# A change to a kernel

A Trainium2 kernel in Tile for eight cores. Each change is traced through the code before it is run; then its result is given, and at the end why.

## The inputs

From the reference program:

~~~python
kernel_name = 'mk_hybrid_d1_jaxref_r8_c8e238'
~~~

The reference program's inputs, by name, type and shape, before any split over the cores:

~~~text
L0_attn_a_x: bfloat16 [4, 512, 256]
L0_attn_a_W_Q: bfloat16 [16, 256, 128]
L0_attn_a_W_K: bfloat16 [16, 256, 128]
L0_attn_a_W_V: bfloat16 [16, 256, 128]
L0_attn_a_W_O: bfloat16 [16, 128, 256]
L0_attn_a_b_Q: bfloat16 [16, 128]
L0_attn_a_b_K: bfloat16 [16, 128]
L0_attn_a_b_V: bfloat16 [16, 128]
L0_attn_a_b_O: bfloat16 [256]
L0_attn_b_Wqa: bfloat16 [256, 64]
L0_attn_b_Wqb: bfloat16 [64, 3072]
L0_attn_b_Wkva: bfloat16 [256, 128]
L0_attn_b_Wkvb: bfloat16 [64, 4096]
L0_attn_b_Wout: bfloat16 [2048, 256]
L0_ffn_conv_w: bfloat16 [256, 2]
L0_ffn_Wq: bfloat16 [256, 128]
L0_ffn_Wk: bfloat16 [256, 128]
L0_ffn_Wv: bfloat16 [256, 256]
L0_ffn_Wg: bfloat16 [256, 256]
L0_ffn_router_w: bfloat16 [16, 16, 2]
L0_ffn_Wout: bfloat16 [256, 256]
~~~

## The kernel

This version passes the check below. Parts that the changes do not touch are left out, as marked.

~~~python
import contextlib
import numpy as np
import ml_dtypes
import concourse.bass as bass
from concourse.libnrt import CoreAddress, get_dma_mask_from_physical, logical_to_physical_core_id
from concourse import mybir
F32 = mybir.dt.float32
BF = mybir.dt.bfloat16
I32 = mybir.dt.int32
AF = mybir.ActivationFunctionType
ALU = mybir.AluOpType
AX = mybir.AxisListType
GROUP = [list(range(8))]
EPS = 1e-5
LO, HI = 1e-25, 1e20
GUARD = mybir.ALL_ENGINES
def eight_engines(mask):
    out, n = 0, 0
    for b in reversed(range(16)):
        if mask >> b & 1 and n < 8:
            out, n = out | 1 << b, n + 1
    assert n == 8
    return out
# ... lines 24 to 67 left out
    st = np.zeros((128, 2, 4, 64), np.float32)
# ... lines 69 to 83 left out
    st = np.concatenate([st, st], axis=3)
# ... lines 85 to 90 left out
def kernel(tc, ins, outs):
    nc = tc.nc
    A = lambda n: ins["L0_attn_a_" + n]
    B = lambda n: ins["L0_attn_b_" + n]
# ... lines 95 to 115 left out
    ):
        def bank(shape, dt=F32):
            return pp.tile(shape, dt, name="bank", tag="bank")
# ... lines 119 to 121 left out
        mhalf = cp.tile([128, 2], F32, name="mhalf")
        nc.gpsimd.memset(mhalf[:], -0.5)
        warm = cp.tile([1, 1], F32, name="warm")
        nc.gpsimd.memset(warm[:], 0.0)
        x_p = ap.tile([128, 4, 256], BF, name="x_p")
# ... lines 127 to 129 left out
        idf = cp.tile([128, 128], F32, name="idf")
        idb = cp.tile([128, 128], BF, name="idb")
        wq = ap.tile([128, 8, 2, 128], BF, name="wq", tag="wq")
        wk = ap.tile([128, 8, 2, 128], BF, name="wk", tag="wk")
        wv = ap.tile([128, 8, 2, 128], BF, name="wv", tag="wv")
        wo = ap.tile([128, 8, 256], BF, name="wo")
        nc.gpsimd.dma_start(out=idb[:], in_=t_idb[:, :])
        def load_w(w, n, h0, eng=nc.sync):
            eng.dma_start(out=w[:, h0:h0 + 4], in_=A(n)[h0:h0 + 4].rearrange("h (p c) e -> p h c e", c=2))
        b8 = ap.tile([8, 3, 128], BF, name="b8")
        nc.scalar.activation(warm[:], warm[:], AF.Exp)
        sel = ap.tile([128, 1], F32, name="sel")
# ... lines 142 to 148 left out
        dmask = ap.tile([128, 128], F32, name="dmask")
# ... lines 150 to 154 left out
        bo_b = ap.tile([128, 256], BF, name="bo_b")
        nc.sync.dma_start(out=bo_b[:], in_=A("b_O")[None, :].broadcast_to((128, 256)))
        ones_f = cp.tile([128, 1], F32, name="ones_f")
        nc.gpsimd.memset(ones_f[:], 1.0)
        def guard(rc, n):
            ok = sp.tile([128, n], F32, name="g_ok", tag="g_ok")
            cnt = sp.tile([128, 1], F32, name="g_cnt", tag="g_cnt")
            nc.vector.tensor_scalar(ok[:], rc, LO, None, ALU.is_ge)
            nc.vector.scalar_tensor_tensor(ok[:], rc, HI, ok[:], ALU.is_le, ALU.mult)
            nc.vector.tensor_reduce(cnt[:], ok[:], AX.X, ALU.add)
            return cnt
        def guard_flag(cnt, n):
            flag = sp.tile([1, 1], I32, name="g_flag", tag="g_flag")
            ps = bank([1, 1])
            nc.tensor.matmul(ps[:], lhsT=ones_f[:], rhs=cnt[:], start=True, stop=True)
            nc.vector.tensor_scalar(flag[:], ps[:], 128.0 * n, None, ALU.is_lt)
            return flag
        def keep_warm(after, n):
            sh = after.shape
            ps = bank([128, 512])
            v = after if after.dtype == BF else after.bitcast(BF)[:, 1::2]
            w = v.shape[-1]
            rhs = v if w >= 512 else v.unsqueeze(1).broadcast_to((sh[0], 512 // w, w))
            if w > 512:
                rhs = v[:, 0:512]
            for _ in range(n):
                nc.tensor.matmul(ps[:], lhsT=idb[:sh[0]], rhs=rhs, start=True, stop=True)
        eps_t = cp.tile([128, 1], F32, name="eps_t")
        nc.gpsimd.memset(eps_t[:], EPS)
        def layernorm(x3, xn3, P, n, after):
            s6 = sp.tile([P, n, 6], F32, name="s6", tag="s6")
            mv = sp.tile([P, n, 2], F32, name="mv", tag="mv")
            rs = sp.tile([P, n], F32, name="rs", tag="rs")
            sd = sp.tile([P, n], F32, name="sd", tag="sd")
# ... lines 189 to 195 left out
            for t in range(n):
                nc.vector.tensor_scalar(xn3[:, t], x3[:, t], mv[:, t, 0:1], rs[:, t:t + 1], ALU.subtract, ALU.mult)
        def load_sqrt(after):
            nc.scalar.activation(warm[:], after, AF.Sqrt, scale=0.0)
        s6 = ap.tile([128, 4, 6], F32, name="a_s6")
        mv = ap.tile([128, 4, 2], F32, name="a_mv")
        ve = ap.tile([128, 4], F32, name="a_ve")
        rs = ap.tile([128, 4], F32, name="a_rs")
        rsc = ap.tile([128, 4], F32, name="a_rsc")
        xT = ap.tile([128, 2, 512], BF, name="xT")
        nc.vector.memset(xT[:, 0], 0.0)
        wth = cp.tile([128, 2, 4, 128], BF, name="wth")
        wtl = cp.tile([128, 2, 4, 128], BF, name="wtl")
# ... lines 209 to 226 left out
        mt = ap.tile([128, 4, 4, 32], BF, name="mt")
# ... lines 228 to 236 left out
        mr = ap.tile([128, 512], BF, name="mr")
        nc.vector.tensor_copy(mr[:], psm[:])
        rsB = ap.tile([128, 512], F32, name="rsB")
        CS = {}
        def rstd_pe():
            CS["r"] = ps = bank([128, 512])
            for t in range(4):
                nc.tensor.matmul(ps[:, 128 * t:128 * t + 128], lhsT=rs[:, t:t + 1].broadcast_to((128, 128)), rhs=idf[:], start=True, stop=True)
        def rstd_dve():
            nc.vector.tensor_copy(rsB[:], CS.pop("r")[:])
        ones = ap.tile([128, 128], BF, name="ones")
        nc.gpsimd.memset(ones[:], 1.0)
        cs = ap.tile([128, 3, 8, 128], BF, name="cs")
        cs_hi = {}
        def colsum_pe(n, h0, h1):
            CS[n, h0] = ps = bank([128, 4, 128])
            first = n is None
            for i, w in enumerate((wq, wk) if first else ((wq, wk, wv)[n],)):
                for c in range(2):
                    nc.tensor.matmul(ps[:, i:i + h1 - h0], lhsT=ones[:], rhs=w[:, h0:h1, c], start=(c == 0), stop=(c == 1))
        def colsum_act(n, h0, h1):
            k = 2 if n is None else h1 - h0
            CS["hi", n, h0] = hi = wp.tile([128, 4, 128], BF, name="cs_hi")
            nc.scalar.copy(hi[:, 0:k], CS[n, h0][:, 0:k])
        def colsum_dve(n, h0, h1):
            k = 2 if n is None else h1 - h0
            dst = cs[:, 0:2, 0] if n is None else cs[:, n, h0:h1]
            nc.vector.scalar_tensor_tensor(dst, CS.pop(("hi", n, h0))[:, 0:k], sel[:, 0:1], CS.pop((n, h0))[:, 0:k], ALU.mult, ALU.add)
        def colsum(n, h0, h1):
            for f in (colsum_pe, colsum_act, colsum_dve):
                f(n, h0, h1)
        bT = cp.tile([128, 3, 8], F32, name="bT")
        bvT = ap.tile([128, 8], BF, name="bvT")
        def biases_pe():
            CS["b"] = psb = bank([128, 3, 8], BF)
            for n in range(3):
                nc.tensor.transpose(psb[:, n], b8[:, n], idb[:8, :8])
        def biases_dve():
            psb = CS.pop("b")
            nc.vector.tensor_copy(bT[:], psb[:])
            nc.vector.tensor_copy(bvT[:], psb[:, 2])
        vh = ap.tile([128, 4, 8, 129], BF, name="vh")
        vl = ap.tile([128, 4, 8, 129], BF, name="vl")
        nc.gpsimd.memset(vl[:, :, :, 128:129], 0.0)
        nc.gpsimd.memset(vh[:, :, :, 128:129], 1.0)
        QK = {}
        def qk_main(h):
            QK[h] = pss = [bank([128, 512]), bank([128, 512])]
            for n, w in enumerate((wq, wk)):
                for c in range(2):
                    nc.tensor.matmul(pss[n][:], lhsT=w[:, h, c], rhs=xT[:, c], start=(c == 0), stop=False)
        def qk_mean(h):
            for n in range(2):
                g = slice(32 * n, 32 * n + 3)
                nc.tensor.matmul(QK[h][n][:], lhsT=cs[g, n, h], rhs=mr[g], start=False, stop=True)
            QK["t", h] = [wp.tile([128, 512], F32, name="qf")] + [wp.tile([128, 512], BF, name=nm) for nm in ("qh", "ql", "kh", "kl")]
        def qk_out(h, which):
            pss, (qf, qh, ql, kh, kl) = QK[h], QK["t", h]
            if which == "qf":
                nc.vector.tensor_tensor(qf[:], pss[0][:], rsB[:], ALU.mult)
            elif which == "kh":
                nc.scalar.copy(kh[:], pss[1][:])
            elif which == "qh":
                nc.scalar.activation(qh[:], qf[:], AF.Identity, bias=bT[:, 0, h:h + 1])
            elif which == "kl":
                nc.vector.tensor_tensor(kl[:], pss[1][:], kh[:], ALU.subtract)
            else:
                nc.vector.scalar_tensor_tensor(ql[:], qf[:], bT[:, 0, h:h + 1], qh[:], ALU.add, ALU.subtract)
        def proj_qk(h):
            if h not in QK:
                qk_main(h)
            qk_mean(h)
            for which in ("qf", "kh", "qh", "kl", "ql"):
                qk_out(h, which)
            return QK["t", h][1:]
        def proj_v(g):
            pss = [bank([128, 4, 128]) for t in range(4)]
            hh = slice(4 * g, 4 * g + 4)
            for t in range(4):
                for c in range(2):
                    nc.tensor.matmul(pss[t][:], lhsT=xT[:, c, 128 * t:128 * t + 128], rhs=wv[:, hh, c], start=(c == 0), stop=False)
            for t in range(4):
                gr = slice(32 * t, 32 * t + 3)
                nc.tensor.matmul(pss[t][:], lhsT=mr[gr, 128 * t:128 * t + 128], rhs=cs[gr, 2, hh], start=False, stop=True)
            for t in range(4):
                nc.scalar.activation(vh[:, t, hh, 0:128], pss[t][:], AF.Identity, scale=rs[:, t:t + 1])
                nc.vector.scalar_tensor_tensor(vl[:, t, hh, 0:128], pss[t][:], rs[:, t:t + 1], vh[:, t, hh, 0:128], ALU.mult, ALU.subtract)
        zh = ap.tile([128, 8, 4, 128], BF, name="zh")
        zl = ap.tile([128, 8, 4, 128], BF, name="zl")
        at_a = (0, 4, 8, 7)
        blk = {(j, q): at_a[j] + q - j for j in range(4) for q in range(j, 4)}
        def scores(qh, ql, kh, kl):
            pf = wp.tile([128, 10, 128], F32, name="pf")
            ph = wp.tile([128, 10, 128], BF, name="ph")
            pl = wp.tile([128, 10, 128], BF, name="pl")
            for js in ((0,), (1, 3), (2,)):
                ps = bank([128, 512])
                n0, o = at_a[js[0]], 0
                for j in js:
                    w = 128 * (4 - j)
                    for k, (kk, qq) in enumerate(((kh, qh), (kl, qh), (kh, ql))):
                        nc.tensor.matmul(ps[:, o:o + w], lhsT=kk[:, 128 * j:128 * j + 128], rhs=qq[:, 128 * j:512], start=(k == 0), stop=(k == 2))
                    o += w
# ... lines 340 to 347 left out
                nc.vector.tensor_copy(ph[:, n0:n1], pf[:, n0:n1])
                nc.gpsimd.tensor_tensor(pl[:, n0:n1], pf[:, n0:n1], ph[:, n0:n1], ALU.subtract)
            return ph, pl
        rcA = ap.tile([128, 8, 4], F32, name="rcA")
        def weighted(h, ph, pl):
            rc = rcA[:, h]
            zn = wp.tile([128, 4, 128], F32, name="zn")
            znh = wp.tile([128, 4, 128], BF, name="znh")
            znl = wp.tile([128, 4, 128], BF, name="znl")
            for half in range(2):
                pz = bank([128, 2, 129])
                for qq in range(2):
                    q = 2 * half + qq
                    seq = []
                    for j in range(q + 1):
                        b = blk[(j, q)]
                        seq += [(ph, vh, b, j), (ph, vl, b, j), (pl, vh, b, j)]
                    for n, (p, v, b, j) in enumerate(seq):
                        nc.tensor.matmul(pz[:, qq], lhsT=p[:, b], rhs=v[:, j, h], start=(n == 0), stop=(n == len(seq) - 1))
                r2 = slice(2 * half, 2 * half + 2)
                nc.vector.reciprocal(rc[:, r2], pz[:, :, 128])
                nc.vector.tensor_tensor(zn[:, r2], pz[:, :, 0:128], rc[:, r2].unsqueeze(2).broadcast_to((128, 2, 128)), ALU.mult)
            nc.scalar.copy(znh[:], zn[:])
            nc.gpsimd.tensor_tensor(znl[:], zn[:], znh[:], ALU.subtract)
            return znh, znl
        def transp(h, znh, znl):
            pt = bank([128, 2, 4, 128], BF)
            for n, z in enumerate((znh, znl)):
                for q in range(4):
                    nc.tensor.transpose(pt[:, n, q], z[:, q], idb[:])
            nc.scalar.copy(zh[:, h], pt[:, 0])
            if h < 7:
                nc.scalar.copy(zl[:, h], pt[:, 1])
            else:
                nc.vector.tensor_copy(zl[:, h], pt[:, 1])
        xr = ap.tile([128, 4, 256], F32, name="xr")
        bo2 = ap.tile([128, 256], F32, name="bo2")
        def bias_rows():
            ps = bank([128, 256])
            for h in range(8):
                nc.tensor.matmul(ps[:], lhsT=bvT[:, h:h + 1].broadcast_to((128, 128)), rhs=wo[:, h], start=(h == 0), stop=(h == 7))
            nc.vector.scalar_tensor_tensor(bo2[:], bo_b[:], 0.5, ps[:], ALU.mult, ALU.add)
            nc.vector.tensor_copy(bo_h[:], bo2[:])
            nc.gpsimd.tensor_tensor(bo_l[:], bo2[:], bo_h[:], ALU.subtract)
            for t in range(2):
                nc.vector.scalar_tensor_tensor(xr[:, t], x_p[:, t], 0.5, bo2[:], ALU.mult, ALU.add)
        bo_h = ap.tile([128, 256], BF, name="bo_h")
        bo_l = ap.tile([128, 256], BF, name="bo_l")
        half = ap.tile([128, 128], BF, name="half")
        nc.vector.tensor_scalar(half[:], idb[:], 0.5, None, ALU.mult)
        def rows_in(qs):
            for q in qs:
                for e, r in ((half, x_p[:, q]), (idb, bo_h[:]), (idb, bo_l[:])):
                    nc.tensor.matmul(po[q][:], lhsT=e[:], rhs=r, start=False, stop=False)
        po = [None] * 4
        def outproj(heads, qs=range(4)):
            for q in qs:
                if po[q] is None:
                    po[q] = bank([128, 256])
                for h in heads:
                    for zz in (zh, zl):
                        nc.tensor.matmul(po[q][:], lhsT=zz[:, h, q], rhs=wo[:, h], start=(h == 0 and zz is zh), stop=(h == 7 and zz is zl))
        cw = cp.tile([128, 2, 2], F32, name="cw")
        rd = cp.tile([128, 256], F32, name="rd")
        wr = cp.tile([128, 2, 16], F32, name="wr")
        wvc = cp.tile([128, 2, 256], F32, name="wvc")
        vm = cp.tile([128, 2, 16], F32, name="vm")
        wvh = cp.tile([128, 2, 256], BF, name="wvh")
        wvl = cp.tile([128, 2, 256], BF, name="wvl")
        lcb = cp.tile([128, 128], BF, name="lcb")
        def ffn_prep():
            ks_src = fk[:].rearrange("p c (h two f) -> p c h two f", two=2, f=4)
            ks_dst = fks[:].rearrange("p c (h two f) -> p c h two f", two=2, f=4)
            for c in range(2):
                nc.gpsimd.tensor_copy(ks_dst[:, c, :, 0], ks_src[:, c, :, 1])
                nc.gpsimd.tensor_scalar(ks_dst[:, c, :, 1], ks_src[:, c, :, 0], -1.0, None, ALU.mult)
            nc.vector.tensor_copy(cw[:], cwb[:])
            nc.vector.tensor_copy(lcb[:], lc[:, 0:128])
            nc.vector.tensor_tensor(rd[:], rwb[:, :, 0], rwb[:, :, 1], ALU.subtract)
            for c in range(2):
                tmp = wvc[:, c]
                nc.vector.tensor_tensor(tmp, fv[:, c], rd[:], ALU.mult)
                nc.vector.tensor_reduce(wr[:, c], tmp.rearrange("p (h v) -> p h v", v=16), AX.X, ALU.add)
                nc.vector.tensor_reduce(vm[:, c], fv[:, c].rearrange("p (h v) -> p h v", v=16), AX.X, ALU.add)
                nc.vector.scalar_tensor_tensor(
                    wvc[:, c].rearrange("p (h v) -> p h v", v=16),
                    vm[:, c].unsqueeze(2).broadcast_to((128, 16, 16)), -1.0 / 16.0,
                    fv[:, c].rearrange("p (h v) -> p h v", v=16), ALU.mult, ALU.add,
                )
            nc.vector.tensor_copy(wvh[:], wvc[:])
            nc.gpsimd.tensor_tensor(wvl[:], wvc[:], wvh[:], ALU.subtract)
            for c in range(2):
                wb = wr[:, c].unsqueeze(1).broadcast_to((128, 4, 16))
                for rep in range(2):
                    places = slice(4 * rep, 4 * rep + 28, 9)
                    hi = wth[:, c].rearrange("p t (s h) -> p (t s) h", h=16)[:, places]
                    lo = wtl[:, c].rearrange("p t (s h) -> p (t s) h", h=16)[:, places]
                    nc.vector.tensor_copy(hi, wb)
                    nc.vector.tensor_tensor(lo, wb, hi, ALU.subtract)
        def safe_a():
            V, M, T = nc.vector, nc.tensor.matmul, nc.tensor.transpose
            SA = 1.0 / float(np.sqrt(128.0))
            neg = wp.tile([128, 128], F32, name="neg", tag="znl")
# ... lines 451 to 455 left out
            with tc.For_i(0, 8) as h:
                one = bass.ds(h, 1)
                qk = []
                wh = wp.tile([128, 3, 128], BF, name="wh", tag="qh")
                for n, w in enumerate((wq, wk)):
# ... lines 461 to 467 left out
                    f = wp.tile([128, 512], F32, name="sq%d" % n, tag="qf")
                    V.tensor_tensor(f[:], ps[:], rsB[:], ALU.mult)
                    if n == 0:
                        V.tensor_tensor(f[:], f[:], bT[:, 0, one].broadcast_to((128, 512)), ALU.add)
                    qk.append(f)
                qf, kf = qk
                vf = wp.tile([128, 4, 128], F32, name="vf", tag="ph")
                wf = wp.tile([128, 256], F32, name="wf", tag="znh")
                V.tensor_tensor(vf[:], vh[:, :, one, 0:128].rearrange("p t o e -> p t (o e)"), vl[:, :, one, 0:128].rearrange("p t o e -> p t (o e)"), ALU.add)
                V.tensor_copy(wf[:], wo[:, one].rearrange("p o f -> p (o f)"))
                zn = wp.tile([128, 4, 128], F32, name="szn", tag="zn")
                zT = wp.tile([128, 4, 128], F32, name="szT", tag="zn")
                for q in range(4):
                    n = 128 * (q + 1)
                    mx, l = (sp.tile([128, 1], F32, name=nm) for nm in ("mx", "sl"))
                    P = wp.tile([128, 512], F32, name="sP", tag="pf")
                    PT = wp.tile([128, 4, 128], F32, name="sPT", tag="pl")
# ... lines 485 to 488 left out
                    V.tensor_reduce(mx[:], P[:, 0:n], AX.X, ALU.max)
                    V.tensor_scalar(P[:, 0:n], P[:, 0:n], mx[:], None, ALU.subtract)
                    nc.scalar.activation(P[:, 0:n], P[:, 0:n], AF.Exp, scale=SA)
                    V.tensor_reduce(l[:], P[:, 0:n], AX.X, ALU.add)
# ... lines 493 to 505 left out
                for q in range(4):
                    pw = bank([128, 256])
                    M(pw[:], lhsT=zT[:, q], rhs=wf[:], start=True, stop=True)
                    V.tensor_tensor(snd[:, q], snd[:, q], pw[:], ALU.add)
        EN = mybir.EngineType
        P, Z, qk = {}, {}, {}
# ... lines 512 to 536 left out
        fq = cp.tile([128, 2, 128], BF, name="fq")
        fk = cp.tile([128, 2, 128], BF, name="fk")
        fks = cp.tile([128, 2, 128], BF, name="fks")
        fv = cp.tile([128, 2, 256], BF, name="fv")
        fg = cp.tile([128, 2, 256], BF, name="fg")
        cwb = cp.tile([128, 2, 2], BF, name="cwb")
        rwb = cp.tile([128, 256, 2], BF, name="rwb")
        for w in (fq[:, 0], fk[:, 0], fv[:, 0], fg[:, 0], cwb[:, 0], rwb[:, 0]):
            nc.gpsimd.tensor_copy(w[0:1, 0:1], P[0][1][0:1, 0, 0:1])
        for w, nm in ((fq, "Wq"), (fk, "Wk"), (fv, "Wv"), (fg, "Wg")):
            nc.sync.dma_start(out=w[:], in_=Fi(nm).rearrange("(p c) e -> p c e", c=2))
        fo = cp.tile([128, 2, 256], BF, name="fo")
# ... lines 549 to 554 left out
        rel = cp.tile([128, 8], F32, name="rel")
        nc.sync.dma_start(out=rel[:], in_=t_rel[:, :])
        hs = cp.tile([128, 2, 128], F32, name="hs")
        nc.sync.dma_start(out=hs[:], in_=t_hs[:, :, :])
        st = cp.tile([128, 2, 4, 128], BF, name="st")
        nc.sync.dma_start(out=st[:], in_=t_st[:, :, :, :])
        eb = cp.tile([128, 4, 2, 128], BF, name="eb")
        nc.sync.dma_start(out=eb[:], in_=t_eb[:, :, :, :])
        eq = cp.tile([128, 4, 128], BF, name="eq")
        nc.sync.dma_start(out=eq[:], in_=t_eq[:, :, :])
        lc = cp.tile([128, 129], F32, name="lc")
        nc.sync.dma_start(out=lc[:], in_=t_lc[:, :])
        wqa = cp.tile([128, 2, 64], BF, name="wqa")
        nc.sync.dma_start(out=wqa[:], in_=B("Wqa").rearrange("(p c) r -> p c r", c=2))
        wkva = cp.tile([128, 2, 128], BF, name="wkva")
        nc.sync.dma_start(out=wkva[:], in_=B("Wkva").rearrange("(p c) r -> p c r", c=2))
        wqb = cp.tile([64, 16, 192], BF, name="wqb")
        nc.sync.dma_start(out=wqb[:], in_=B("Wqb").rearrange("r (h e) -> r h e", h=16))
        wkvb = cp.tile([64, 16, 256], BF, name="wkvb")
        nc.sync.dma_start(out=wkvb[:], in_=B("Wkvb").rearrange("r (h e) -> r h e", h=16))
        wob = cp.tile([128, 16, 256], BF, name="wob")
        nc.sync.dma_start(out=wob[:], in_=B("Wout").rearrange("(h e) f -> e h f", h=16))
        pid = nc.sync.partition_id()
        rope = cp.tile([128, 2, 64], F32, name="rope")
        nc.sync.dma_start(out=rope[:], in_=t_rope[bass.ds(pid, 1)].rearrange("o p k i -> (o p) k i"))
        cosb = cp.tile([128, 64], BF, name="cosb")
        nc.gpsimd.tensor_copy(cosb[:], rope[:, 0])
        mask = cp.tile([128, 16], BF, name="mask")
        nc.sync.dma_start(out=mask[:], in_=t_mask[bass.ds(pid, 1)].rearrange("o p i -> (o p) i"))
# ... lines 584 to 606 left out
        with tc.manual_schedule(engines={EN.PE, EN.DVE, EN.Activation}):
# ... lines 608 to 619 left out
            for q in range(2, 4):
                nc.scalar.copy(snd[:, q], po[q][:])
            bad_a = nc.values_load(flag_a[:], engines=GUARD, min_val=0, max_val=1)
        with tc.If(bad_a):
            safe_a()
        rcv = cp.tile([64, 8, 256], F32, name="rcv")
# ... lines 626 to 629 left out
        x1 = cp.tile([128, 2, 256], F32, name="x1")
        rv = rcv[:].rearrange("p (a b k) f -> p a b k f", a=2, b=2)
        nc.vector.tensor_tensor(x1[0:64, 0], rv[:, 0, 0, 0], rv[:, 0, 0, 1], ALU.add)
        nc.vector.tensor_tensor(x1[64:128, 0], rv[:, 0, 1, 0], rv[:, 0, 1, 1], ALU.add)
        nc.gpsimd.tensor_tensor(x1[64:128, 1], rv[:, 1, 1, 0], rv[:, 1, 1, 1], ALU.add)
        nc.vector.tensor_tensor(x1[0:64, 1], rv[:, 1, 0, 0], rv[:, 1, 0, 1], ALU.add)
        wqT = cp.tile([128, 16, 64], BF, name="wqT")
        wkT = cp.tile([128, 16, 2, 64], BF, name="wkT")
        load_sqrt(snd[0:1, 3, 0:1])
        ptq = bank([128, 16, 64], BF)
        for h in range(16):
            nc.tensor.transpose(ptq[:, h], wqb[:, h, 0:128], idb[:64, :64])
        nc.scalar.copy(wqT[:], ptq[:])
        for g in range(2):
            ptk = bank([128, 8, 2, 64], BF)
            for h in range(8):
                for z in range(2):
                    nc.tensor.transpose(ptk[:, h, z], wkvb[:, 8 * g + h, 128 * z:128 * z + 128], idb[:64, :64])
            (nc.vector.tensor_copy, nc.scalar.copy)[g](wkT[:, 8 * g:8 * g + 8], ptk[:])
        keep_warm(wkT[:].rearrange("p a b c -> p (a b c)"), 6)
        wqp = cp.tile([64, 8, 2, 64], BF, name="wqp")
        wqs = cp.tile([64, 8, 2, 64], BF, name="wqs")
        wq4 = wqb[:].rearrange("p (a b) e -> p a b e", b=2)
        for par in range(2):
            src = wq4[:, :, par, 128:192]
            s2 = src.rearrange("p a (j two) -> p a j two", two=2)
            d2 = wqs[:, :, 1 - par].rearrange("p a (j two) -> p a j two", two=2)
            nc.gpsimd.tensor_copy(wqp[:, :, 1 - par], src)
            nc.gpsimd.tensor_scalar(d2[:, :, :, 0], s2[:, :, :, 1], -1.0, None, ALU.mult)
            nc.gpsimd.tensor_copy(d2[:, :, :, 1], s2[:, :, :, 0])
        wks = cp.tile([128, 2, 64], BF, name="wks")
        s2 = wkva[:, :, 64:128].rearrange("p c (j two) -> p c j two", two=2)
        d2 = wks[:].rearrange("p c (j two) -> p c j two", two=2)
        nc.gpsimd.tensor_scalar(d2[:, :, :, 0], s2[:, :, :, 1], -1.0, None, ALU.mult)
        nc.gpsimd.tensor_copy(d2[:, :, :, 1], s2[:, :, :, 0])
        a_stack.close()
        b_stack = contextlib.ExitStack()
# ... lines 667 to 669 left out
        wqn = bp.tile([64, 8, 2, 64], BF, name="wqn")
        vo = bp.tile([128, 8, 256], BF, name="vo")
        def nope_weights():
            pss = []
            for g in range(2):
                ps = bank([64, 8, 64])
                for h in range(8):
                    nc.tensor.matmul(ps[:, h], lhsT=wqT[:, 8 * g + h], rhs=wkT[:, 8 * g + h, 0], start=True, stop=True)
                pss.append(ps)
            return pss
        def nope_copy(pss):
            for g, ps in enumerate(pss):
                nc.scalar.copy(wqn[:, 4 * g:4 * g + 4].rearrange("p a b c -> p (a b) c"), ps[:])
        def value_out(gs):
            pss = []
            for g in gs:
                ps = bank([128, 2, 256])
                pss.append((g, ps))
                for m in range(2):
                    for par in range(2):
                        h = 2 * (2 * g + m) + par
                        nc.tensor.matmul(ps[64 * par:64 * par + 64, m], lhsT=wkT[:, h, 1], rhs=wob[:, h], start=True, stop=True)
            return pss
        def value_out_copy(pss):
            for g, ps in pss:
                nc.scalar.copy(vo[:, 2 * g:2 * g + 2], ps[:])
        def ffn(xin, xout, last, flag=None, redo=None):
            V, S, G, M = nc.vector, nc.scalar, nc.gpsimd, nc.tensor.matmul
            t128 = lambda dt, nm, w=256: fp.tile([128, 2, w], dt, name=nm)
            xn, a, u, hf = (t128(F32, n) for n in ("f_xn", "f_a", "f_u", "f_hf"))
            hh, hl = t128(BF, "f_hh"), t128(BF, "f_hl")
            layernorm(xin[:], xn[:], 128, 2, AF.Tanh)
            keep_warm(xin[:, 1], 6 if last else 4)
            if flag is not None:
                with tc.If(nc.values_load(flag[:], engines=GUARD, min_val=0, max_val=1)):
                    redo()
# ... lines 706 to 710 left out
            for c in range(2):
                S.activation(a[:, c], pt[c][:], AF.Identity, scale=cw[:, c, 1:2])
                V.scalar_tensor_tensor(a[:, c, 64:256], pt[c][:, 0:192], cw[:, c, 0:1], a[:, c, 64:256], ALU.mult, ALU.add)
            if last:
                keep_warm(xin[:, 1], 3)
                keep_warm(a[:, 0], 4)
            else:
                pno = nope_weights()
                pvo = value_out((2, 3))
            for c in range(2):
                S.activation(u[:, c], a[:, c], AF.Tanh, scale=0.5)
                V.scalar_tensor_tensor(hf[:, c], u[:, c], 1.0, a[:, c], ALU.add, ALU.mult)
            for c in range(2):
                S.copy(hh[:, c], hf[:, c])
                V.tensor_tensor(hl[:, c], hf[:, c], hh[:, c], ALU.subtract)
            if not last:
                nope_copy(pno)
                value_out_copy(pvo[:1])
            pq, pk, pks = (bank([128, 256]) for _ in range(3))
            pd = bank([128, 2, 64])
            def router(c, n, x):
                for t in range(4):
                    xt = x[:, c, 64 * t:64 * t + 64]
                    M(pd[:, 0], lhsT=wth[:, c, t], rhs=xt, start=(c + n + t == 0), stop=(c == 1 and n == 1 and t == 3))
                    if n == 0:
                        M(pd[:, 0], lhsT=wtl[:, c, t], rhs=xt, start=False, stop=False)
            def into(p, w, c, n, x):
                M(p[:], lhsT=w[:, c], rhs=x[:, c], start=(c + n == 0), stop=(c == 1 and n == 1))
            xs = ((0, hh), (1, hl))
            for n, x in xs:
                into(pq, fq, 0, n, x)
                into(pk, fk, 0, n, x)
                router(0, n, x)
                into(pks, fks, 0, n, x)
            for p, w in ((pq, fq), (pk, fk)):
                for n, x in xs:
                    into(p, w, 1, n, x)
            for n, x in xs:
                router(1, n, x)
            for n, x in xs:
                into(pks, fks, 1, n, x)
            def proj(dst, w_hi, w_lo=None, lo=True, after=None):
                prods = [(w_hi, hh)] + ([(w_hi, hl)] if lo else []) + ([(w_lo, hh)] if w_lo is not None else [])
                k, end = 0, 2 * len(prods) - 1
                for c in range(2):
                    for w, x in prods:
                        M(dst, lhsT=w(c), rhs=x[:, c], start=(k == 0), stop=(k == end))
                        k += 1
                        if k == 2 and after:
                            after()
            sb = sp.tile([128, 64], BF, name="f_sb")
# ... lines 762 to 764 left out
            def signs():
                for t in range(4):
                    M(psg[:, 64 * t:64 * t + 64], lhsT=eq[:, t], rhs=sb[:], start=True, stop=True)
            proj(pv[:, 0], lambda c: wvh[:, c, 0:128], lambda c: wvl[:, c, 0:128], after=signs)
            uq, q4 = (fp.tile([128, 256], F32, name=n) for n in ("f_uq", "f_q4"))
            sg = fp.tile([128, 256], BF, name="f_sg")
            S.activation(uq[:], pq[:], AF.Tanh, scale=0.25)
            kds, sss = [], []
            for d in (1, 2, 3):
                w = 64 * (4 - d)
                kds.append(fp.tile([128, w], F32, name="f_kd%d" % d))
                S.activation(kds[-1][:], pk[:, 0:w], AF.Identity, scale=rel[:, d:d + 1])
            kss = []
            for d in (1, 2, 3):
                w = 64 * (4 - d)
                kss.append(fp.tile([128, w], F32, name="f_ks%d" % d))
                S.activation(kss[-1][:], pks[:, 0:w], AF.Identity, scale=rel[:, 4 + d:5 + d])
                G.tensor_tensor(kds[d - 1][:], kds[d - 1][:], kss[-1][:], ALU.add)
                if d == 1:
                    S.copy(sg[:], psg[:])
            V.scalar_tensor_tensor(q4[:], uq[:], 1.0, pq[:], ALU.add, ALU.mult)
            off = (0, 256, 448, 576)
            pr = fp.tile([128, 640], F32, name="f_pr")
            pa = bank([128, 2, 256])
            V.tensor_tensor(pr[:, 0:256], q4[:], pk[:], ALU.mult)
            for d in (1, 2, 3):
                w = 64 * (4 - d)
                sss.append(fp.tile([128, w], BF, name="f_ss%d" % d))
                V.tensor_tensor(sss[-1][:], sg[:, 0:w], sg[:, 64 * d:256], ALU.mult)
            vs = t128(F32, "f_vs")
            S.copy(vs[:, 0], pv[:, 0])
            if not last:
                value_out_copy(pvo[1:])
            for c in range(2):
                M(pa[:, c], lhsT=hs[:, c], rhs=pr[:, 0:256], start=True, stop=True)
            proj(pv[:, 1], lambda c: wvh[:, c, 128:256], lambda c: wvl[:, c, 128:256])
            M(pd[:, 1], lhsT=lcb[:], rhs=sb[:], start=True, stop=True)
            S.copy(vs[:, 1], pv[:, 1])
            p1, pb = bank([128, 2, 192]), bank([128, 2, 192])
            for d in (1, 2, 3):
                w = 64 * (4 - d)
# ... lines 806 to 808 left out
                for c in range(2):
                    if d == 1:
                        M(p1[:, c], lhsT=hs[:, c], rhs=pr[:, 256:448], start=True, stop=True)
                    if d == 3:
                        M(pb[:, c], lhsT=hs[:, c], rhs=pr[:, 448:640], start=True, stop=True)
            ab, s2, cnt, w0 = (sp.tile([128, 64], F32, name="f_w%d" % n) for n in range(4))
            S.activation(ab[:], pd[:, 0], AF.Abs)
            S.activation(ab[:], ab[:], AF.Exp, scale=-0.5)
            S.activation(cnt[:], pd[:, 1], AF.Identity, scale=2.0)
            pg = bank([128, 2, 256])
            for m in range(2):
                proj(pg[:, m], lambda c: fg[:, c, 128 * m:128 * m + 128], lo=not last)
            ug, og = t128(F32, "f_ug"), t128(F32, "f_og")
            S.activation(ug[:], pg[:], AF.Tanh, scale=0.25)
            if not last:
                pvo = value_out((0, 1))
            rt = float(np.sqrt(2048.0 * EPS))
            G.tensor_scalar(s2[:], ab[:], rt, rt, ALU.mult, ALU.add)
            G.tensor_tensor(cnt[:], cnt[:], sb[:], ALU.mult)
            G.tensor_scalar(cnt[:], cnt[:], lc[:, 128:129], None, ALU.add)
            G.tensor_tensor(cnt[:], cnt[:], s2[:], ALU.mult)
            G.tensor_tensor(w0[:], cnt[:], cnt[:], ALU.mult)
            ob, tm = t128(F32, "f_ob"), t128(F32, "f_tm", 384)
            for c in range(2):
                V.tensor_tensor(ob[:, c], pa[:, c], vs[:, c], ALU.mult)
            V.tensor_tensor(tm[:, :, 0:192], p1[:], vs[:, :, 0:192], ALU.mult)
            V.tensor_tensor(ob[:, :, 64:256], ob[:, :, 64:256], tm[:, :, 0:192], ALU.add)
            V.tensor_tensor(tm[:, :, 192:320], pb[:, :, 0:128], vs[:, :, 0:128], ALU.mult)
            V.tensor_tensor(tm[:, :, 320:384], pb[:, :, 128:192], vs[:, :, 0:64], ALU.mult)
            V.tensor_tensor(ob[:, :, 128:256], ob[:, :, 128:256], tm[:, :, 192:320], ALU.add)
            V.tensor_tensor(ob[:, :, 192:256], ob[:, :, 192:256], tm[:, :, 320:384], ALU.add)
            keep_warm(tm[:, 0, 0:256], 5)
            sqh = t128(BF, "f_sqh")
            for c in range(2):
                if last:
                    V.tensor_tensor(sqh[:, c], ob[:, c], ob[:, c], ALU.mult)
                else:
                    S.activation(sqh[:, c], ob[:, c], AF.Square)
            load_sqrt(ab[0:1, 0:1])
            sqs = [sqh]
            if not last:
                sq, sql = t128(F32, "f_sq"), t128(BF, "f_sql")
                V.tensor_tensor(sq[:], ob[:], ob[:], ALU.mult)
                V.tensor_tensor(sql[:], sq[:], sqh[:], ALU.subtract)
                sqs.append(sql)
            V.scalar_tensor_tensor(ug[:], ug[:], 1.0, pg[:], ALU.add, ALU.mult)
            G.tensor_tensor(og[:], ob[:], ug[:], ALU.mult)
            pw = bank([128, 64])
            for n, x in enumerate(sqs):
                for c in range(2):
                    for t in range(4):
                        M(pw[:], lhsT=st[:, c, t], rhs=x[:, c, 64 * t:64 * t + 64], start=(n + c + t == 0), stop=(n == len(sqs) - 1 and c == 1 and t == 3))
            keep_warm(sqh[:, 1], 6)
            wv_, rs = (sp.tile([128, 64], F32, name=n) for n in ("f_wv", "f_rs"))
            rsb = sp.tile([128, 64], BF, name="f_rsb")
            V.tensor_tensor(wv_[:], pw[:], w0[:], ALU.add)
            sd = sp.tile([128, 64], F32, name="f_sd")
            S.activation(sd[:], wv_[:], AF.Sqrt)
            if not last:
                value_out_copy(pvo)
            V.reciprocal(rs[:], sd[:])
            V.tensor_copy(rsb[:], rs[:])
            rows = slice(0, 64) if last else slice(0, 128)
            if not last:
                V.tensor_tensor(rsb[64:128], rs[64:128], rsb[64:128], ALU.subtract)
            yh = t128(BF, "f_yh")
            ys = [yh]
            po = [bank([128, 256]) for t in range(2)]
            pbc = [bank([128, 2, 128]) for t in range(2)]
            for t in range(4):
                for c in range(2):
                    M(pbc[t // 2][:, c, 64 * (t % 2):64 * (t % 2) + 64], lhsT=eb[rows, t, c], rhs=rsb[rows], start=True, stop=True)
            keep_warm(sqh[:, 1], 1 if last else 3)
            half = lambda x, t: x[:, :, 128 * t:128 * t + 128]
            if last:
                for t in range(2):
                    V.tensor_tensor(half(yh, t), half(og, t), pbc[t][:], ALU.mult)
            else:
                yf, yl = t128(F32, "f_yf"), t128(BF, "f_yl")
                ys.append(yl)
                for t in range(2):
                    V.tensor_tensor(half(yf, t), half(og, t), pbc[t][:], ALU.mult)
                    S.copy(half(yh, t), half(yf, t))
                for t in range(2):
                    V.tensor_tensor(half(yl, t), half(yf, t), half(yh, t), ALU.subtract)
            for t in range(2):
                for n, y in enumerate(ys):
                    for c in range(2):
                        M(po[t][:], lhsT=y[:, c, 128 * t:128 * t + 128], rhs=fo[:, c], start=(n + c == 0), stop=(n == len(ys) - 1 and c == 1))
            for t in range(2):
                V.scalar_tensor_tensor(xout[:, t], po[t][:], 0.25, xin[:, t], ALU.mult, ALU.add)
        x2 = bp.tile([128, 2, 256], F32, name="x2")
        with tc.manual_schedule(engines={EN.PE, EN.DVE, EN.Activation}):
            ffn(x1, x2, 0)
        xn = wp.tile([128, 2, 256], BF, name="b_xn")
        xT = bp.tile([128, 2, 256], BF, name="b_xT")
        kown = cp.tile([128, 4, 64], BF, name="kown")
        kt1 = wp.tile([128, 4, 64], F32, name="kt1")
        kt2 = wp.tile([128, 4, 64], F32, name="kt2")
        qa = bp.tile([64, 256], BF, name="qa")
        rb = lambda s, k, n: rope[s, k].unsqueeze(1).broadcast_to((s.stop - s.start, n, 64))
        hi64 = slice(64, 128)
        k1 = cp.tile([128, 8, 4, 64], BF, name="k1")
        qE = bp.tile([128, 16, 8, 16], BF, name="qE")
        qO = bp.tile([128, 16, 8, 16], BF, name="qO")
        perm = lambda ap: ap.rearrange("p a (j i) -> p j a i", i=16)
        pairs = lambda ap: ap.unsqueeze(1).broadcast_to((128, 8, 64))
        QB = {}
        def q_pe(b):
            QB[b] = [bank([128, 8, 64]) for _ in range(3)]
            for dst, w in zip(QB[b], (wqp, wqs, wqn)):
                for a in range(8):
                    nc.tensor.matmul(dst[:, a], lhsT=w[:, a].rearrange("p b c -> p (b c)"), rhs=qa[:, 64 * b:64 * b + 64], start=True, stop=True)
        def q_raw(b):
            QB[b].append(wp.tile([128, 8, 64], BF, name="q_t0"))
            nc.scalar.copy(QB[b][3][:], QB[b][0][:])
        def q_nope(b, par):
            nc.scalar.copy((qE, qO)[par][0:64, 4 * b:4 * b + 4], perm(QB[b][2][64 * par:64 * par + 64]))
        def q_sin(b):
            QB["s", b] = t2 = wp.tile([128, 8, 64], BF, name="q_t2")
            nc.vector.tensor_tensor(t2[:], QB[b][1][:], rb(slice(0, 128), 1, 8), ALU.mult)
        def q_cos(b):
            QB["c", b] = t1 = wp.tile([128, 8, 64], BF, name="q_t1")
            if len(QB[b]) == 4:
                nc.vector.tensor_tensor(t1[:], QB[b][3][:], pairs(cosb[:]), ALU.mult)
            else:
                nc.vector.tensor_tensor(t1[:], QB[b][0][:], rb(slice(0, 128), 0, 8), ALU.mult)
        def q_rope(b, par):
            p = slice(64 - 64 * par, 128 - 64 * par)
            (nc.gpsimd, nc.vector)[par].tensor_tensor(
                (qE, qO)[par][64:128, 4 * b:4 * b + 4], perm(QB["c", b][p]), perm(QB["s", b][p]), ALU.add)
        kE = bp.tile([128, 4, 4, 8, 16], BF, name="kE")
        ca = bp.tile([128, 4, 4, 65], BF, name="ca")
        nc.gpsimd.memset(ca[:, :, :, 64:65], 1.0)
        oT = bp.tile([128, 8, 4, 64], BF, name="oT")
        SB = 1.0 / float(np.sqrt(192.0))
        x3 = bp.tile([128, 2, 256], F32, name="x3")
        first = (0, 4, 8, 7)
        on = {}
        negm = bp.tile([128, 16], BF, name="negm")
        nc.gpsimd.tensor_scalar(negm[:], mask[:], -1.0, 1e30, ALU.add, ALU.mult)
        def k_cp(b):
            nc.vector.tensor_copy(kE[:, b], k1[:, :, b].rearrange("p c (j i) -> p j c i", i=16))
        def k_pe(b):
            QB["k", b] = pc = bank([128, 4, 64], BF)
            for j in range(4):
                nc.tensor.transpose(pc[:, j], kE[0:64, b, j].rearrange("p c i -> p (c i)"), idb[:64, :64])
        def k_ca(b):
            nc.vector.tensor_copy(ca[:, b, :, 0:64], QB["k", b][:])
        GROUPS = ((0, (0,)), (4, (1, 3)), (8, (2,)))
        SP, Ps = {}, {}
        def S_pe(n):
            b, par = divmod(n, 2)
            SP[n] = []
            for at, js in GROUPS:
                ps = bank([128, 4, 8, 16])
                k = 0
                for j in js:
                    last = j in (1, 2)
                    nc.tensor.matmul(
                        ps[:, k:k + 4 - j], lhsT=kE[:, b, j].rearrange("p c i -> p (c i)"),
                        rhs=(qE, qO)[par][:, 4 * b + j:4 * b + 4], start=True, stop=last,
                    )
                    if not last:
                        nc.tensor.matmul(ps[:, k], lhsT=idb[:], rhs=negm[:].unsqueeze(1).broadcast_to((128, 8, 16)), start=False, stop=True)
                    k += 4 - j
                SP[n].append((ps, at, k))
        def S_exp(n):
            Ps[n] = P = wp.tile([128, 10, 8, 16], BF, name="P%d" % (n % 2))
            for ps, at, k in SP.pop(n):
                nc.scalar.activation(P[:, at:at + k], ps[:, 0:k], AF.Exp, scale=SB)
        def S_mask(n):
            for j in (1, 2):
                p = Ps[n][:, first[j]]
                nc.vector.tensor_tensor(p, p, mask[:].unsqueeze(1).broadcast_to((128, 8, 16)), ALU.mult)
        def PV_pe(n):
            P, b = Ps.pop(n), n // 2
            SP["o", n] = po = bank([128, 4, 65])
            for jq in range(4):
                for k, j in enumerate(range(jq, -1, -1)):
                    nc.tensor.matmul(po[:, jq], lhsT=P[:, first[j] + jq - j].rearrange("p a i -> p (a i)"), rhs=ca[:, b, j], start=(k == 0), stop=(k == jq))
        def PV_dve(n):
            po, rc = SP.pop(("o", n)), rcB[:, n]
            nc.vector.reciprocal(rc, po[:, :, 64])
            on[n] = wp.tile([128, 4, 64], BF, name="on%d" % (n % 2))
            nc.vector.tensor_tensor(on[n][:], po[:, :, 0:64], rc.unsqueeze(2).broadcast_to((128, 4, 64)), ALU.mult)
        def b_transp_pe(b):
            SP["t", b] = pto = bank([128, 4, 8, 16], BF)
            for par in range(2):
                for jq in range(4):
                    nc.tensor.transpose(pto[64 * par:64 * par + 64, jq].rearrange("p h i -> p (h i)"), on[2 * b + par][:, jq], idb[:])
        def b_transp_dve(b):
            nc.vector.tensor_copy(oT[:, :, b].rearrange("p h (j i) -> p j h i", i=16), SP.pop(("t", b))[:])
        def b_out(t):
            pf_ = bank([128, 256])
            for a in range(8):
                nc.tensor.matmul(pf_[:], lhsT=oT[:, a, 2 * t:2 * t + 2].rearrange("p b i -> p (b i)"), rhs=vo[:, a], start=(a == 0), stop=(a == 7))
            nc.vector.tensor_tensor(x3[:, t], pf_[:], x2[:, t], ALU.add)
        rcB = bp.tile([128, 8, 4], F32, name="rcB")
        def safe_b():
            V, M, T = nc.vector, nc.tensor.matmul, nc.tensor.transpose
            neg = wp.tile([128, 128], F32, name="b_neg")
            mb = wp.tile([128, 8, 16], BF, name="b_mb", tag="s_q")
# ... lines 1012 to 1015 left out
            with tc.For_i(0, 4) as b:
                one = bass.ds(b, 1)
                cab = wp.tile([128, 4, 65], BF, name="s_ca")
                V.tensor_copy(cab[:], ca[:, one].rearrange("p o j c -> p (o j) c"))
                for par in range(2):
                    kk, qq = kE, (qE, qO)[par]
                    kb = wp.tile([128, 4, 128], BF, name="s_k")
                    qb = wp.tile([128, 4, 128], BF, name="s_q")
                    V.tensor_copy(kb[:], kk[:, one].rearrange("p o j c i -> p (o j) (c i)"))
                    V.tensor_copy(qb[:], qq[:, bass.ds(4 * b, 4)].rearrange("p j a i -> p j (a i)"))
                    ob = wp.tile([128, 4, 64], BF, name="s_on%d" % par, tag="on%d" % par)
                    on["safe", par] = ob
                    for q in range(4):
                        n = 128 * (q + 1)
                        mx, l = (sp.tile([128, 1], F32, name=nm) for nm in ("mx", "sl"))
                        P = wp.tile([128, 512], F32, name="s_P")
                        PT = wp.tile([128, 4, 128], BF, name="s_PT")
# ... lines 1033 to 1036 left out
                        V.tensor_reduce(mx[:], P[:, 0:n], AX.X, ALU.max)
                        V.tensor_scalar(P[:, 0:n], P[:, 0:n], mx[:], None, ALU.subtract)
                        nc.scalar.activation(P[:, 0:n], P[:, 0:n], AF.Exp, scale=SB)
                        pt = bank([128, 4, 128])
# ... lines 1041 to 1156 left out
        x4 = bp.tile([128, 2, 256], BF, name="x4")
        fin = [cp.tile([128, 8, 256], BF, name="fin%d" % t) for t in range(2)]
# ... lines 1159 to 1184 left out
~~~

## The check

Each version is built for the chip and then run in the instruction-level simulator with its race detector on. The run must end, and the outputs must be finite and agree with the reference within bounds. A version can fail by a data race, a semaphore race, a deadlock, NaN or inf, wrong values, a read of memory that it has not written, or a refusal by the build. The simulator fills memory that was never written with NaN and refuses most reads of bytes that still belong to an earlier tile. Tile gives a tile its slot at its first write; tiles of one tag take their slots in the order in which the code first writes them, while other ready work may be reordered; a deadlock over slots is found when the kernel is built.

## Change 1, to the kernel above

~~~diff
--- before.py
+++ after.py
@@ -415,7 +415,9 @@
         wvh = cp.tile([128, 2, 256], BF, name="wvh")
         wvl = cp.tile([128, 2, 256], BF, name="wvl")
         lcb = cp.tile([128, 128], BF, name="lcb")
+        stf = cp.tile([128, 2, 4, 128], F32, name="stf")
         def ffn_prep():
+            nc.gpsimd.tensor_copy(stf[:], st[:])
             ks_src = fk[:].rearrange("p c (h two f) -> p c h two f", two=2, f=4)
             ks_dst = fks[:].rearrange("p c (h two f) -> p c h two f", two=2, f=4)
             for c in range(2):
@@ -719,9 +721,9 @@
                 pvo = value_out((2, 3))
             for c in range(2):
                 S.activation(u[:, c], a[:, c], AF.Tanh, scale=0.5)
-                V.scalar_tensor_tensor(hf[:, c], u[:, c], 1.0, a[:, c], ALU.add, ALU.mult)
-            for c in range(2):
-                S.copy(hh[:, c], hf[:, c])
+                V.scalar_tensor_tensor(hh[:, c], u[:, c], 1.0, a[:, c], ALU.add, ALU.mult)
+                G.scalar_tensor_tensor(hf[:, c], u[:, c], 1.0, a[:, c], ALU.add, ALU.mult)
+            for c in range(2):
                 V.tensor_tensor(hl[:, c], hf[:, c], hh[:, c], ALU.subtract)
             if not last:
                 nope_copy(pno)
@@ -736,19 +738,18 @@
                         M(pd[:, 0], lhsT=wtl[:, c, t], rhs=xt, start=False, stop=False)
             def into(p, w, c, n, x):
                 M(p[:], lhsT=w[:, c], rhs=x[:, c], start=(c + n == 0), stop=(c == 1 and n == 1))
-            xs = ((0, hh), (1, hl))
-            for n, x in xs:
-                into(pq, fq, 0, n, x)
-                into(pk, fk, 0, n, x)
-                router(0, n, x)
-                into(pks, fks, 0, n, x)
-            for p, w in ((pq, fq), (pk, fk)):
-                for n, x in xs:
-                    into(p, w, 1, n, x)
-            for n, x in xs:
-                router(1, n, x)
-            for n, x in xs:
-                into(pks, fks, 1, n, x)
+            for c in range(2):
+                into(pq, fq, c, 0, hh)
+                into(pk, fk, c, 0, hh)
+                router(c, 0, hh)
+                into(pks, fks, c, 0, hh)
+            for c in range(2):
+                into(pq, fq, c, 1, hl)
+                into(pk, fk, c, 1, hl)
+            for c in range(2):
+                router(c, 1, hl)
+            for c in range(2):
+                into(pks, fks, c, 1, hl)
             def proj(dst, w_hi, w_lo=None, lo=True, after=None):
                 prods = [(w_hi, hh)] + ([(w_hi, hl)] if lo else []) + ([(w_lo, hh)] if w_lo is not None else [])
                 k, end = 0, 2 * len(prods) - 1
@@ -822,43 +823,39 @@
             S.activation(ug[:], pg[:], AF.Tanh, scale=0.25)
             if not last:
                 pvo = value_out((0, 1))
+            ob, tm = t128(F32, "f_ob"), t128(F32, "f_tm", 384)
+            for c in range(2):
+                V.tensor_tensor(ob[:, c], pa[:, c], vs[:, c], ALU.mult)
+            V.tensor_tensor(tm[:, :, 0:192], p1[:], vs[:, :, 0:192], ALU.mult)
+            G.tensor_tensor(ob[:, 1, 64:256], ob[:, 1, 64:256], tm[:, 1, 0:192], ALU.add)
+            V.tensor_tensor(tm[:, :, 192:320], pb[:, :, 0:128], vs[:, :, 0:128], ALU.mult)
+            V.tensor_tensor(tm[:, :, 320:384], pb[:, :, 128:192], vs[:, :, 0:64], ALU.mult)
+            G.tensor_tensor(ob[:, 1, 128:256], ob[:, 1, 128:256], tm[:, 1, 192:320], ALU.add)
+            G.tensor_tensor(ob[:, 1, 192:256], ob[:, 1, 192:256], tm[:, 1, 320:384], ALU.add)
+            V.tensor_tensor(ob[:, 0, 64:256], ob[:, 0, 64:256], tm[:, 0, 0:192], ALU.add)
+            V.tensor_tensor(ob[:, 0, 128:256], ob[:, 0, 128:256], tm[:, 0, 192:320], ALU.add)
+            V.tensor_tensor(ob[:, 0, 192:256], ob[:, 0, 192:256], tm[:, 0, 320:384], ALU.add)
+            keep_warm(tm[:, 0, 0:256], 5 if last else 2)
+            sq = t128(BF if last else F32, "f_sqh")
+            if last:
+                V.tensor_tensor(sq[:, 0], ob[:, 0], ob[:, 0], ALU.mult)
+            else:
+                S.activation(sq[:, 0], ob[:, 0], AF.Square)
+            V.tensor_tensor(sq[:, 1], ob[:, 1], ob[:, 1], ALU.mult)
+            load_sqrt(ab[0:1, 0:1])
             rt = float(np.sqrt(2048.0 * EPS))
             G.tensor_scalar(s2[:], ab[:], rt, rt, ALU.mult, ALU.add)
             G.tensor_tensor(cnt[:], cnt[:], sb[:], ALU.mult)
             G.tensor_scalar(cnt[:], cnt[:], lc[:, 128:129], None, ALU.add)
             G.tensor_tensor(cnt[:], cnt[:], s2[:], ALU.mult)
             G.tensor_tensor(w0[:], cnt[:], cnt[:], ALU.mult)
-            ob, tm = t128(F32, "f_ob"), t128(F32, "f_tm", 384)
-            for c in range(2):
-                V.tensor_tensor(ob[:, c], pa[:, c], vs[:, c], ALU.mult)
-            V.tensor_tensor(tm[:, :, 0:192], p1[:], vs[:, :, 0:192], ALU.mult)
-            V.tensor_tensor(ob[:, :, 64:256], ob[:, :, 64:256], tm[:, :, 0:192], ALU.add)
-            V.tensor_tensor(tm[:, :, 192:320], pb[:, :, 0:128], vs[:, :, 0:128], ALU.mult)
-            V.tensor_tensor(tm[:, :, 320:384], pb[:, :, 128:192], vs[:, :, 0:64], ALU.mult)
-            V.tensor_tensor(ob[:, :, 128:256], ob[:, :, 128:256], tm[:, :, 192:320], ALU.add)
-            V.tensor_tensor(ob[:, :, 192:256], ob[:, :, 192:256], tm[:, :, 320:384], ALU.add)
-            keep_warm(tm[:, 0, 0:256], 5)
-            sqh = t128(BF, "f_sqh")
-            for c in range(2):
-                if last:
-                    V.tensor_tensor(sqh[:, c], ob[:, c], ob[:, c], ALU.mult)
-                else:
-                    S.activation(sqh[:, c], ob[:, c], AF.Square)
-            load_sqrt(ab[0:1, 0:1])
-            sqs = [sqh]
-            if not last:
-                sq, sql = t128(F32, "f_sq"), t128(BF, "f_sql")
-                V.tensor_tensor(sq[:], ob[:], ob[:], ALU.mult)
-                V.tensor_tensor(sql[:], sq[:], sqh[:], ALU.subtract)
-                sqs.append(sql)
             V.scalar_tensor_tensor(ug[:], ug[:], 1.0, pg[:], ALU.add, ALU.mult)
             G.tensor_tensor(og[:], ob[:], ug[:], ALU.mult)
             pw = bank([128, 64])
-            for n, x in enumerate(sqs):
-                for c in range(2):
-                    for t in range(4):
-                        M(pw[:], lhsT=st[:, c, t], rhs=x[:, c, 64 * t:64 * t + 64], start=(n + c + t == 0), stop=(n == len(sqs) - 1 and c == 1 and t == 3))
-            keep_warm(sqh[:, 1], 6)
+            for c in range(2):
+                for t in range(4):
+                    M(pw[:], lhsT=(st if last else stf)[:, c, t], rhs=sq[:, c, 64 * t:64 * t + 64], start=(c + t == 0), stop=(c == 1 and t == 3))
+            keep_warm(sq[:, 1], 6)
             wv_, rs = (sp.tile([128, 64], F32, name=n) for n in ("f_wv", "f_rs"))
             rsb = sp.tile([128, 64], BF, name="f_rsb")
             V.tensor_tensor(wv_[:], pw[:], w0[:], ALU.add)
@@ -878,7 +875,7 @@
             for t in range(4):
                 for c in range(2):
                     M(pbc[t // 2][:, c, 64 * (t % 2):64 * (t % 2) + 64], lhsT=eb[rows, t, c], rhs=rsb[rows], start=True, stop=True)
-            keep_warm(sqh[:, 1], 1 if last else 3)
+            keep_warm(sq[:, 1], 1 if last else 3)
             half = lambda x, t: x[:, :, 128 * t:128 * t + 128]
             if last:
                 for t in range(2):
~~~

### Trace

1. The hunks, in order.
 - `stf`, a `cp` tile [128,2,4,128] F32, 4096 bytes per partition. `ffn_prep` now begins with a Pool copy from `st`.
 - Activation stage: DVE writes `hh` (BF) directly, Pool writes `hf` (F32), and the two `S.copy(hh…)` go.
 - Projections: all `hh` products for c=0,1 come first, then `hl`. This touches banks `pq`, `pk`, `pd`, `pks`.
 - `ob`/`tm` block moved ahead of the `s2`/`cnt`/`w0` block. The half c=1 is added on Pool. `f_sqh` is F32 when not last, and `f_sq`/`f_sql` disappear. Warm count becomes 2 when not last.
 - `pw` uses one pass of 8 matmuls with `stf` or `st`. Two `keep_warm` calls read `sq`.

2. `stf` and its source. `ffn_prep` is a closure and its call is in left-out lines. It already reads `lc[:, 0:128]`, and `lc` is bound and loaded after `st`. So at any working call `st` is bound as well, with its `dma_start(out=st[:], in_=t_st…)` already traced. Is the name `st` the chip tile and not the host array? The numpy `st` lives outside `kernel`; inside it `st = cp.tile(...)` is local. Shapes agree: 2*4*128 = 1024 elements on both sides. Pool may read and write SBUF. Every element of `stf` is written before `pw` reads it.

3. Can the Pool copy form a cycle with the DMA of `st`? The sync loads of `fq` and others wait for Pool copies from `P[0][1]`, traced earlier. The `st` load has no dependency on later Pool work, and the added copy follows both in program order. Each edge points backward in that order.

4. Space. `stf` adds 4096 bytes. Per buffer of the FFN pool, `f_sqh` grows from 1024 to 2048, while `f_sq` (2048) and `f_sql` (1024) vanish, so that pool loses 2048 bytes per buffer. During the first attention phase `cp` coexists with the `ap` tiles, and there the growth may be the full 4096. The pool lines and their `bufs` are left out, so the total cannot be formed; this remains open.

5. Activation stage, c=0. `S.activation(u[:,0], a[:,0], Tanh)`, then DVE computes (u+1)*a into `hh`, rounded to BF. Pool computes the same expression into `hf` in F32. For c=1 the same. Then `V.tensor_tensor(hl, hf, hh, subtract)` needs both writers, and Tile records both edges. The residual is that of the rounded value unless the two engines round fp32 differently in the last bit, which `hl` absorbs anyway since it subtracts the actual `hh`. Values hold.

6. Is `G.scalar_tensor_tensor` legal? Its operands `u`, `a`, `hf` are SBUF F32, so the no-PSUM rule for GpSimd is met. The printed kernel calls only `tensor_tensor`, `tensor_scalar`, `tensor_copy`, `memset` on Pool. It even writes `G.tensor_scalar(cnt, cnt, lc…, add)` followed by `G.tensor_tensor(cnt, cnt, s2, mult)` where one such instruction would serve. The Trainium skill does not say whether the GpSimd engine takes a scalar_tensor_tensor. The printed lines neither prove nor refuse it; it remains the main doubt of this stage.

7. Accumulation flags after the reorder. `into(pq, fq, 0, 0, hh)` has start true, (1,0) neither, (0,1) neither, (1,1) stop. The same holds for `pk` and `pks`. Router: (c0,n0,t0) start; t=1..3 and the `wtl` products no start; (c1,n0) `c+n+t` is 1..4, no start; (0,1) is 1..4; (1,1,t3) stop. `pd[:,1]` shares the bank and gets its start from `lcb` later, after `pd[:,0]` has finished accumulating. In the Trainium skill's PSUM page a first_mm clears bits over the bank and not data, so the finished half is intact. First writes of the banks stay `pq`, `pk`, `pd`, `pks`.

8. PE order and `hl`: the `hh` products precede all `hl` products. PE waits on `hl` only at the second loop, and neither `hl` nor `hf` needs PE after that. No loop of waits.

9. The `ob` block. DVE writes `ob[:,0]`, `ob[:,1]`, and `tm[:,:,0:192]`. Pool then adds `tm[:,1,0:192]` into `ob[:,1,64:256]`, while DVE writes `tm[:,:,192:320]`, disjoint bytes. The second Pool add covers `ob[:,1,128:256]` with `tm[:,1,192:320]`, the third 192:256 with 320:384. Overlap between consecutive Pool adds: each Q7 core serves its own 16 partitions in both, so no core reads partitions of another, and Tile tracks the dependency as well. DVE does the c=0 half with the same slices. All six slices match the former whole-tensor adds: 192, 128, 64 wide. `pa`, `p1`, `pb` are read only by DVE.

10. `sq`. Not last: ACT squares `ob[:,0]`; DVE multiplies `ob[:,1]` after the third Pool add, by Tile's edge. Last: both on DVE into BF. `load_sqrt(ab…)` follows Square in the manual ACT order; `ab` is already written by the two activations above. `s2`, `cnt`, `w0` only moved; `w0` still precedes `V.tensor_tensor(wv_, pw, w0, add)`. `ug` and `og` stay after `ob` is complete.

11. `pw`. Not last: `stf` F32 with `sq` F32; last: `st` BF with `sq` BF. fp32 pairs already occur in `M(pa…, lhsT=hs, rhs=pr)`. Flags: start at c+t=0, stop at c=1,t=3. The fp32 product replaces the hi/lo split, so accuracy does not fall.

12. `keep_warm(sq[:,1], …)` with F32: bitcast to BF and `[:,1::2]` gives 256 columns, unsqueezed and broadcast to 2x256, as with F32 `xin[:,1]`. No removed name remains in the printed lines: both `keep_warm` reads of `sqh` were replaced.

13. Bank slots. At `keep_warm(tm…)` the live banks are `pg` and two from `value_out((0,1))`; `pa`, `p1`, `pb` have their DVE readers before it. Allocation order of `bank` is unchanged, and no bank reader moved behind a later bank's writer. The `pg` reader still precedes `pw`.

14. Weighing. Data flow, flags, slots and values all close. The riskiest new access is the DVE read of `ob[:,1]` after Pool's adds, closed by Tile's tracked edge from the third add. Two build questions stay open: the Pool `scalar_tensor_tensor`, and 4096 more bytes in `cp`. Nothing printed makes either a certain refusal, so a pass is the likelier forecast, with a build refusal as the alternative.

Verdict before the run: it passes the check (chance of passing: 62 in 100).

### Result

The version was refused by the build.

~~~text
ValueError: I-1669: Engine Pool is invalid for TensorScalarPtr instruction. Must be DVE. A scalar_tensor_tensor runs only on the Vector engine (DVE), and the compiler refuses the program. Use nc.vector.scalar_tensor_tensor
~~~

## Trying a fix

Step 6 left this fault open: I-1669 refuses Pool for TensorScalarPtr, here `G.scalar_tensor_tensor` into `hf[:, c]`. It is the only printed Pool call of that form. The repair must compute `(u + 1) * a` with operations already on Pool; moving it to `V` would undo the intended split.

~~~diff
--- before.py
+++ after.py
@@ -723,5 +723,6 @@
                 S.activation(u[:, c], a[:, c], AF.Tanh, scale=0.5)
                 V.scalar_tensor_tensor(hh[:, c], u[:, c], 1.0, a[:, c], ALU.add, ALU.mult)
-                G.scalar_tensor_tensor(hf[:, c], u[:, c], 1.0, a[:, c], ALU.add, ALU.mult)
+                G.tensor_scalar(hf[:, c], u[:, c], 1.0, None, ALU.add)
+                G.tensor_tensor(hf[:, c], hf[:, c], a[:, c], ALU.mult)
             for c in range(2):
                 V.tensor_tensor(hl[:, c], hf[:, c], hh[:, c], ALU.subtract)
~~~

Both new instructions use forms that printed lines already issue on Pool, and both write `hf` while leaving `u` intact for the DVE. Each core rereads only its own partitions, and `hl` waits for the second write. No tile or bank is added. The refusal may have hidden a shortage of space from the 4096 bytes of `stf`, whose pool totals are not printed; that is the main remaining risk, and a pass is likelier. Chance of passing: 77 in 100.

The patched version passed the check.

The run confirms that Pool accepts the `tensor_scalar` and `tensor_tensor` pair, and that the rest of the change builds and passes, `stf` included. It does not test the reordered projections or the `ob` block apart, and the patched version was not run on a chip. The patch cures the fault and keeps `hf` on Pool. It gives up the single fused instruction: each `c` costs two Pool instructions. No other printed line needs the same repair.

## Why change 1 failed

A `scalar_tensor_tensor` is an instruction of the Vector engine alone. The rule comes from the build's message, and it goes by the kind of instruction: that all the operands are F32 tiles in SBUF does not help. Before the change, `V.scalar_tensor_tensor` wrote `hf`, and every other printed instruction of that kind was on `nc.vector` or `V`, which kept these lines within the rule.

On a chip. The build refuses this version, so no program exists and nothing reaches a chip.

The trace in hindsight. Step 6 reached the exact line and left it open, and step 14 then counted an unproved instruction as a likely pass. The assumption was that an operation with SBUF operands may run on Pool unless a page forbids it.

The printed code leaned the other way. The compute work given to Pool before the change is two-tensor operations, `tensor_scalar`, copy and memset. The list in step 6 leaves out `nc.gpsimd.dma_start`, which loads `idb`, but that is no compute instruction and changes nothing here. Step 6 itself noted that `cnt` takes two Pool instructions where one `scalar_tensor_tensor` would do. That evidence should have lowered the forecast.

The space doubt of step 4 is answered: the patched version keeps `stf` and builds. The flags of step 7 and the bank order of step 13 hold in it too.

To carry over. When a change moves an instruction to another engine, check that the engine accepts that instruction kind, apart from its operands' memory. A `scalar_tensor_tensor` must be issued on the Vector engine.
